# A change to a kernel

A Trainium2 kernel in Tile for eight cores. Each change is traced through the code before it is run; then its result is given, and at the end why.

## The inputs

From the reference program:

~~~python
kernel_name = 'mk_adaln_ffn_d1_seqx_r2_286705'
~~~

The reference program's inputs, by name, type and shape, before any split over the cores:

~~~text
x: bfloat16 [2, 2048, 512]
cond_1024: bfloat16 [2, 512]
L0_cond_Wx: bfloat16 [512, 512]
L0_cond_Wh: bfloat16 [512, 512]
L0_cond_b: bfloat16 [512]
L0_ffn_w1: bfloat16 [2048, 512]
L0_ffn_b1: bfloat16 [2048]
L0_ffn_w2: bfloat16 [512, 2048]
L0_ffn_b2: bfloat16 [512]
~~~

## The kernel

This version passes the check below.

~~~python
import ml_dtypes
import numpy as np
from contextlib import ExitStack
import concourse.bass as bass
import concourse.tile as tile
from concourse import libnrt, mybir
from concourse.replica_groups import get_dma_mask_from_physical
F32 = mybir.dt.float32
F16 = mybir.dt.float16
BF16 = mybir.dt.bfloat16
ALU = mybir.AluOpType
ACTF = mybir.ActivationFunctionType
AX = mybir.AxisListType
ENG = mybir.EngineType
W = 18
L = 8
S = W + L
TOWN = 256
C = TOWN // L
CC = C + 1
HC = -(-S // L)
NT = C + HC
NR = 2 * NT
PITCH = CC + 1
GROUP = [list(range(8))]
MAGIC = 12582912.0
TOL = 2.0 ** -8
def input_shard_spec():
    cores = ("core_a", "core_b", "hbm")
    return {"L0_ffn_w1": (cores, None), "L0_ffn_w2": (cores, None)}
def rank_tables():
    t = np.zeros((8, NR, 2 * NR + 24), np.float32)
    for r in range(8):
        halo = float(r > 0)
        for b in range(2):
            for c in range(C):
                t[r, b * C + c, b * NT + HC + c] = 1.0
            for c in range(HC):
                t[r, 2 * C + b * HC + c, b * NT + c] = halo
            t[r, 0, NR + b * NT:NR + b * NT + HC] = halo
            t[r, 0, NR + b * NT + HC:NR + (b + 1) * NT] = 1.0
        for i in range(24):
            t[r, i, 2 * NR + i] = 1.0 if i >= 8 else float(r == 0)
    return t.astype(ml_dtypes.bfloat16)
def to_first(arm):
    rank = arm.logical % 8
    phys = lambda n: libnrt.logical_to_physical_core_id(n, arm.node_id_4)
    first = phys(arm.logical - rank)
    masks = [get_dma_mask_from_physical(phys(arm.logical - rank + r), first) for r in range(8)]
    return rank, libnrt.PhysicalAddress.from_phys(first, node_id=arm.node_id_4), masks
def kernel(tc, ins, outs):
    nc = tc.nc
    x, cond = ins["x"], ins["cond_1024"]
    Wx, Wh, rb = ins["L0_cond_Wx"], ins["L0_cond_Wh"], ins["L0_cond_b"]
    w1, b1, w2, b2 = ins["L0_ffn_w1"], ins["L0_ffn_b1"], ins["L0_ffn_w2"], ins["L0_ffn_b2"]
    out = outs[0]
    es = ExitStack()
    with es:
        P = es.enter_context(tc.sbuf_pool(name="main", bufs=1))
        rn = ExitStack()
        R = rn.enter_context(tc.sbuf_pool(name="rnn", bufs=1, reuse_waits="tile"))
        hp = rn.enter_context(tc.sbuf_pool(name="hist", bufs=3, reuse_waits="tile"))
        pp = rn.enter_context(tc.psum_pool(name="ring", bufs=1))
        pop = pp.tile([128, 512], F32, name="pop")
        ring = [[None] * 3, [None] * 3]
        for i in (1, 0, 2):
            for b in range(2):
                ring[b][i] = pp.tile([128, 512], F32, name=f"ps{b}{i}")
        tpp = pp.tile([128, 512], F32, name="tpp")
        order_kept = ExitStack()
        order_kept.enter_context(tc.manual_schedule())
        tab_d = nc.inline_tensor(rank_tables(), name="rank_tables")
        eye_d = nc.inline_tensor(np.eye(128, dtype=np.float32), name="eye_f32")
        swap_d = nc.inline_tensor(np.roll(np.eye(128), 64, axis=0).astype(ml_dtypes.bfloat16), name="swap_bf16")
        J0 = (-S) % L
        xo = [R.tile([NR, J0, 512], BF16, name="xo0"), R.tile([NR, L - J0, 512], BF16, name="xo1")]
        tab = R.tile([NR, 2 * NR + 24], BF16, name="tab")
        wxs = R.tile([128, 4, 512], BF16, name="wxs")
        whs = R.tile([128, 4, 512], BF16, name="whs")
        small = R.tile([24, 128], BF16, name="small")
        zero = P.tile([128, 512], BF16, name="zero")
        nc.vector.memset(zero[:], 0.0)
        eye = P.tile([128, 128], F32, name="eye")
        eye255 = P.tile([128, 128], F32, name="eye255")
        biasT = R.tile([128, 4 * NR], F32, name="biasT")
        rbz = R.tile([128, 512], BF16, name="rbz")
        nc.gpsimd.memset(rbz[:], 0.0)
        maskz = R.tile([128, NR], BF16, name="maskz")
        nc.gpsimd.memset(maskz[:], 0.0)
        nc.scalar.dma_start(out=wxs[:], in_=Wx[:, :].rearrange("(k p) h -> p k h", p=128))
        apid = nc.scalar.partition_id()
        nc.scalar.dma_start(out=tab[:], in_=tab_d[bass.ds(apid, 1), :, :].rearrange("o p f -> (o p) f"))
        nc.gpsimd.dma_start(out=rbz[0:1, :], in_=rb[:].unsqueeze(0))
        nc.gpsimd.dma_start(out=small[0:8, :], in_=cond[:, :].rearrange("b (k p) -> (b k) p", p=128))
        nc.gpsimd.dma_start(out=small[8:24, :], in_=b1[:].rearrange("(m p) -> m p", p=128))
        pid = nc.sync.partition_id()
        xv = x[:, :, :].rearrange("b (c j) d -> b c (j d)", j=L)
        hoff = nc.s_assert_within(pid * C - HC * (pid > 0), 0, 7 * C)
        def load_x(part, lo, hi):
            for p0, n, off in ((0, C, pid * C), (2 * C, HC, hoff)):
                nc.sync.dma_start(out=xo[part][p0:p0 + 2 * n, :, :].rearrange("p j d -> p (j d)"),
                                  in_=xv[:, bass.ds(off, n), lo * 512:hi * 512])
        load_x(1, J0, L)
        load_x(0, 0, J0)
        nc.scalar.dma_start(out=whs[:], in_=Wh[:, :].rearrange("(k p) h -> p k h", p=128))
        act0 = R.tile([128, 1], F32, name="act0")
        nc.scalar.activation(act0[:], zero[:, 0:1], ACTF.Tanh)
        w1s = R.tile([128, 2, 512], BF16, name="w1s")
        nc.sync.dma_start(out=w1s[:], in_=w1[:, :].rearrange("(h p) d -> p h d", p=128))
        w2s = P.tile([128, 1024], BF16, name="w2s")
        for h in range(2):
            nc.sync.dma_start(out=w2s[h * 64:(h + 1) * 64, :], in_=w2[:, h * 1024:(h + 1) * 1024])
        nc.sync.dma_start(out=eye[:], in_=eye_d[:, :])
        swap = P.tile([128, 128], BF16, name="swap")
        nc.sync.dma_start(out=swap[:], in_=swap_d[:, :])
        b2s = P.tile([128, 512], BF16, name="b2s")
        nc.sync.dma_start(out=b2s[:], in_=b2[:].unsqueeze(0).broadcast_to([128, 512]))
        xr = P.tile([128, 4, 512], BF16, name="xr")
        for b in range(2):
            nc.sync.dma_start(out=xr[:, 2 * b:2 * b + 2, :], in_=x[b, bass.ds(pid * TOWN, TOWN), :].rearrange(
                "(g p) d -> p g d", p=128))
        xT = [R.tile([128, 4, NR], BF16, name=f"xT{i}") for i in range(3)]
        xw = R.tile([128, L, 4, 2, NT], F32, name="xw")
        h0c = R.tile([128, 4, NR], BF16, name="h0c")
        b1T = P.tile([128, 16], F32, name="b1T")
        hfin = P.tile([128, L, 2, 4, PITCH], F16, name="hfin")
        hwarm = P.tile([128, 2, 4, PITCH], F16, name="hwarm")
        eyeh = P.tile([128, 128], F16, name="eyeh")
        eyeb = P.tile([128, 128], BF16, name="eyeb")
        nc.gpsimd.memset(h0c[:], 0.0)
        pieces = [(g, lo, lo + 256) for g in range(4) for lo in (0, 256)]
        gath = [P.tile([128, 8, hi - lo], BF16, name=f"gath{g}{lo}") for g, lo, hi in pieces]
        for b in range(2):
            for i in range(3):
                for rep in range(1 + (i < 2) + (b > i)):
                    nc.tensor.matmul(ring[b][i][:], lhsT=zero[:, 0:128], rhs=zero[:], start=True, stop=True,
                                     skip_group_check=True)
        order = [(s - S) % L for s in range(L)]
        tbank = lambda i: {1: ring[0][0], 2: ring[0][1]}.get(i, tpp)
        pbank = lambda i: {0: ring[1][1], 1: ring[1][0]}.get(i, pop)
        def turn(i):
            t = tbank(i)
            xs = xo[0][:, order[i], :] if order[i] < J0 else xo[1][:, order[i] - J0, :]
            for k in range(4):
                nc.tensor.matmul(t[:, k * NR:(k + 1) * NR], lhsT=xs[:, k * 128:(k + 1) * 128],
                                 rhs=tab[:, 0:NR], start=True, stop=True, skip_group_check=True)
            v = t[:, 0:4 * NR].rearrange("p (k t) -> p k t", k=4)
            if i == 0:
                nc.vector.tensor_copy(xT[i % 3][:], v)
            else:
                nc.scalar.copy(xT[i % 3][:], v)
        def project(i):
            j = order[i]
            t = pbank(i)
            for m in range(4):
                o = t[:, m * NR:(m + 1) * NR]
                ms = slice(m * 128, (m + 1) * 128)
                for k in range(4):
                    nc.tensor.matmul(o, lhsT=wxs[:, k, ms], rhs=xT[i % 3][:, k, :], start=(k == 0), stop=(k == 3 and j > 0),
                                     skip_group_check=True)
                if j == 0:
                    for k in range(4):
                        nc.tensor.matmul(o, lhsT=whs[:, k, ms], rhs=h0c[:, k, :], start=False, stop=(k == 3),
                                         skip_group_check=True)
            nc.vector.tensor_tensor(xw[:, j].rearrange("p m b t -> p (m b t)"), t[:, 0:4 * NR], biasT[:], ALU.add)
        def xslice(s, b, half):
            t = s - S
            j = t % L
            off = (t - j) // L + HC
            return xw[:, j, 2 * half:2 * half + 2, b, off:off + CC]
        def bank(s, b, half):
            return ring[b][(2 * s + half) % 3][:, 0:2 * CC].rearrange("p (m c) -> p m c", m=2)
        def prefill(s, b, half):
            nc.vector.tensor_copy(bank(s, b, half), xslice(s, b, half))
        def state(s, b):
            if s >= W:
                return hfin[:, s - W, b]
            if s == W - 1:
                return hwarm[:, b]
            return states[s, b][:]
        states = {}
        def step(s, b):
            if s < W - 1:
                states[s, b] = hp.tile([128, 4, PITCH], F16, name=f"h{b}")
            new = state(s, b)
            if s == 0:
                for half in range(2):
                    nc.scalar.activation(new[:, 2 * half:2 * half + 2, 1:], xslice(0, b, half), ACTF.Tanh)
            else:
                old = state(s - 1, b)
                for half in range(2):
                    for k2 in range(2):
                        for mm in range(2):
                            m = 2 * half + mm
                            for k in (2 * k2, 2 * k2 + 1):
                                nc.tensor.matmul(bank(s, b, half)[:, mm, :], lhsT=whs[:, k, m * 128:(m + 1) * 128],
                                                 rhs=old[:, k, 1:], start=False, stop=(k == 3), skip_group_check=True)
                    nc.scalar.activation(new[:, 2 * half:2 * half + 2, 1:], bank(s, b, half), ACTF.Tanh)
            if 0 < s < S - 1:
                prefill(s + 1, b, 0)
                prefill(s + 1, b, 1)
        msg1 = P.tile([128, 1], F16, name="msg1")
        m1 = P.tile([128, 1], F32, name="m1")
        s1 = P.tile([128, 1], F32, name="s1")
        i1 = P.tile([128, 1], F32, name="i1")
        red1 = P.tile([128, 1], F16, name="red1")
        q1a = P.tile([128, L, 2, 4, C], F16, name="q1a")
        q1 = P.tile([128, L, 2, 4, C], BF16, name="q1")
        shared = {}
        sc1 = P.tile([128, 16], F32, name="sc1")
        bq1 = P.tile([128, 16], F32, name="bq1")
        r1 = P.tile([128, 16], F32, name="r1")
        def first_scales(st):
            sw1 = wall1[:, :, 1024:1028].bitcast(F32)
            nc.vector.tensor_scalar(sc1[:].rearrange("p (r h) -> p r h", r=8), sw1, st[:], None, ALU.mult)
            yield
            nc.vector.reciprocal(r1[:], sc1[:])
            yield
            nc.vector.tensor_tensor(bq1[:], b1T[:], r1[:], ALU.mult)
            yield
            nc.vector.tensor_scalar(bq1[:], bq1[:], MAGIC, MAGIC, ALU.add, ALU.subtract)
            yield
            nc.vector.tensor_tensor(bq1[:], bq1[:], sc1[:], ALU.mult)
            yield
        def early_max():
            nc.vector.tensor_reduce(msg1[:], hfin[:, 0, 0, :, 2:], AX.XY, ALU.max)
            shared["g1"] = global_max(msg1[:], 1, "g1", 0.0, F16)
        def early_reduce():
            nc.vector.tensor_reduce(red1[:], shared["g1"][:], AX.X, ALU.max)
        def early_spread():
            nc.tensor.matmul(pop[:, 0:128], lhsT=red1[:].broadcast_to([128, 128]), rhs=eyeh[:], start=True, stop=True,
                             skip_group_check=True)
        def early_scale():
            nc.vector.tensor_reduce(m1[:], pop[:, 0:128], AX.X, ALU.max)
        def early_step():
            nc.vector.tensor_scalar(s1[:], m1[:], 1e-8, 1.0 / 255.0, ALU.max, ALU.mult)
        def early_inverse():
            nc.vector.reciprocal(i1[:], s1[:])
        def q_first(eng, lo, hi, b0=0, b1=2):
            eng.tensor_scalar(q1a[:, lo:hi, b0:b1].rearrange("p j b k c -> p (j b k) c"),
                              hfin[:, lo:hi, b0:b1, :, 2:].rearrange("p j b k c -> p (j b k) c"), i1[:], 1024.0,
                              ALU.mult, ALU.add)
        def q_second(lo, hi):
            nc.vector.tensor_scalar(q1[:, lo:hi].rearrange("p j b k c -> p (j b k c)"),
                                    q1a[:, lo:hi].rearrange("p j b k c -> p (j b k c)"), 1024.0, 1024.0, ALU.max,
                                    ALU.subtract)
        msgw1 = R.tile([128, 1024 + 4], BF16, name="msgw1")
        msgw2 = P.tile([128, 1024 + 256], BF16, name="msgw2")
        wall1 = P.tile([128, 8, 1024 + 4], BF16, name="wall1")
        wall2 = P.tile([128, 8, 1024 + 256], BF16, name="wall2")
        am = P.tile([128, 4], F32, name="am")
        amb = P.tile([128, 1], BF16, name="amb")
        w2row = P.tile([128, 128], F32, name="w2row")
        w2sw = msgw2[:, 1024:1280].bitcast(F32)
        m1536 = P.tile([128, 1], F32, name="m1536")
        nc.gpsimd.memset(m1536[:], -1536.0)
        c1024 = P.tile([128, 1], F32, name="c1024")
        nc.gpsimd.memset(c1024[:], 1024.0)
        inv = P.tile([128, 4], F32, name="inv")
        sw = P.tile([128, 4], F32, name="sw")
        w1q = R.tile([128, 2, 512], F16, name="w1q")
        w2q = P.tile([128, 1024], F16, name="w2q")
        pm = P.tile([128, 8], F32, name="pm")
        def piece_max(i, src):
            nc.vector.tensor_reduce(pm[:, i:i + 1], src, AX.X, ALU.max, apply_absolute_value=True)
        def row_scale(lo, hi, n):
            nc.vector.tensor_scalar(sw[0:n, lo:hi], am[0:n, lo:hi], 1e-8, 1.0 / 127.0, ALU.max, ALU.mult)
            nc.vector.reciprocal(inv[0:n, lo:hi], sw[0:n, lo:hi])
        def w1_max(i):
            piece_max(i, w1s[:, i // 2, (i % 2) * 256:(i % 2) * 256 + 256])
        def w1_turn(hh):
            t = tpp[:].bitcast(F16).rearrange("p (k f) -> p k f", k=4)
            for k in range(4):
                nc.tensor.transpose(t[:, k, hh * 128:(hh + 1) * 128], w1q[:, hh, k * 128:(k + 1) * 128], eyeh[:])
        def w1_out(hh, k):
            c = k * 256 + hh * 128
            nc.vector.tensor_scalar(msgw1[:, c:c + 128], tpp[:].bitcast(F16)[:, c:c + 128], 1536.0, None, ALU.subtract)
        def gather(dst, src, stream):
            with tc.collective(replica_groups=GROUP, shared_outs=[dst], sems=1, stream=stream) as cc:
                inc = cc.remote_dma_broadcast_einops(dst, src, remote_sem=cc.sems[0], repeat="R p f -> S p R f")
                cc.wait_inc(cc.sems[0], inc, acquire=[dst])
        def w1_send():
            nc.vector.tensor_copy(msgw1[:, 1024:1028].bitcast(F32), sw[:, 0:2])
            gather(wall1[:], msgw1[:], "w1")
        def global_max(msgt, n, name, floor, dtype=F32):
            allm = P.tile([128, 8 * n + n], dtype, name=f"allm{name}")
            nc.gpsimd.memset(allm[:, 8 * n:], floor)
            gather(allm[:, 0:8 * n].rearrange("p (r n) -> p r n", r=8), msgt, name)
            return allm
        def w2_max(i):
            piece_max(4 + i, w2s[:, i * 256:(i + 1) * 256])
        def w2_combine():
            nc.vector.tensor_reduce(amb[:], pm[:, 4:8], AX.X, ALU.max)
        def w2_spread():
            nc.tensor.matmul(pop[:, 0:128], lhsT=amb[:].broadcast_to([128, 128]), rhs=eyeb[:], start=True, stop=True,
                             skip_group_check=True)
            nc.tensor.matmul(pop[:, 128:129], lhsT=swap[:], rhs=amb[:], start=True, stop=True, skip_group_check=True)
        def w2_row():
            nc.vector.tensor_copy(w2row[:], pop[:, 0:128])
            nc.vector.tensor_tensor(am[:, 2:3], pop[:, 128:129], amb[:], ALU.max)
        def w2_step():
            nc.vector.tensor_tensor(w2row[:, 0:64], w2row[:, 0:64], w2row[:, 64:128], ALU.max)
            nc.vector.tensor_scalar(sw[:, 2:3], am[:, 2:3], 1e-8, 1.0 / 127.0, ALU.max, ALU.mult)
        def w2_inverse():
            nc.vector.reciprocal(inv[:, 2:3], sw[:, 2:3])
            nc.vector.tensor_scalar(w2sw[:, 0:64], w2row[:, 0:64], 1e-8, 1.0 / 127.0, ALU.max, ALU.mult)
        def w2_inverses(i):
            nc.vector.reciprocal(w2sw[:, 64 + 16 * i:80 + 16 * i], w2sw[:, 16 * i:16 * i + 16])
        def w2_quant():
            for q in range(2):
                nc.gpsimd.tensor_scalar(w2q[:, q * 512:(q + 1) * 512], w2s[:, q * 512:(q + 1) * 512], inv[:, 2:3], 1536.0,
                                        ALU.mult, ALU.add)
        def w2_turn():
            t = tpp[:].bitcast(F16)
            for f in range(8):
                nc.tensor.transpose(t[:, f * 128:(f + 1) * 128], w2q[:, f * 128:(f + 1) * 128], eyeh[:])
        def w2_out(q):
            nc.scalar.activation(msgw2[:, q * 512:(q + 1) * 512], tpp[:].bitcast(F16)[:, q * 512:(q + 1) * 512],
                                 ACTF.Identity, bias=m1536[:])
        def w1_max_all():
            nc.vector.tensor_reduce(am[:, 0:2], pm[:, 0:4].rearrange("p (h i) -> p h i", h=2), AX.X, ALU.max)
            nc.vector.tensor_scalar(sw[:, 0:2], am[:, 0:2], 1e-8, 1.0 / 127.0, ALU.max, ALU.mult)
        def w1_quant():
            nc.vector.reciprocal(inv[:, 0:2], sw[:, 0:2])
            for hh in range(2):
                nc.gpsimd.tensor_scalar(w1q[:, hh, :], w1s[:, hh, :], inv[:, hh:hh + 1], 1536.0, ALU.mult, ALU.add)
        w1_outs = [lambda hh=hh, k=k: w1_out(hh, k) for hh in range(2) for k in range(4)]
        middle = {7: [w1_outs[0]], 8: [w1_outs[2]], 9: [w1_outs[4]], 10: [w1_outs[6]], 12: [w2_spread], 13: [w2_step],
                  S - 5: [early_reduce], S - 4: [early_spread], S - 3: [early_step]}
        extra = {
            1: [lambda: w1_max(0), lambda: w1_max(1), lambda: nc.gpsimd.tensor_copy(eyeh[:], eye[:]),
                lambda: nc.gpsimd.tensor_copy(eyeb[:], eye[:]),
                lambda: nc.gpsimd.tensor_scalar(eye255[:], eye[:], 1.0 / 255.0, None, ALU.mult)],
            2: [lambda: w1_max(2), lambda: w1_max(3)],
            3: [w1_max_all, lambda: w2_max(0)],
            4: [w1_quant, lambda: w2_max(1)],
            5: [lambda: w2_max(2), lambda: w2_max(3)],
            6: [lambda: w1_turn(0)],
            7: [lambda: w1_turn(1), w1_outs[1]],
            8: [w1_outs[3]],
            9: [w1_outs[5]],
            10: [w1_outs[7], w1_send],
            11: [w2_combine],
            12: [w2_row],
            13: [w2_inverse],
            14: [lambda: w2_inverses(0)],
            15: [lambda: w2_inverses(1)],
            16: [lambda: w2_inverses(2)],
            17: [lambda: w2_inverses(3)],
            W: [w2_quant],
            S - 4: [early_scale],
            S - 3: [early_inverse, lambda: q_first(nc.gpsimd, 2, 4)],
            S - 2: [lambda: q_first(nc.vector, 0, 2), lambda: q_second(0, 2)],
        }
        nc.vector.tensor_copy(maskz[0:1, :], tab[0:1, NR:2 * NR])
        notfirst = P.tile([1, 1], F32, name="notfirst")
        nc.gpsimd.tensor_copy(notfirst[:], tab[0:1, NR:NR + 1])
        turn(0)
        for m in range(4):
            nc.tensor.matmul(pop[:, m * NR:(m + 1) * NR], lhsT=rbz[:, m * 128:(m + 1) * 128], rhs=maskz[:], start=True,
                             stop=True, skip_group_check=True)
        nc.scalar.copy(biasT[:], pop[:, 0:4 * NR])
        turn(1)
        project(0)
        project(1)
        for b in range(2):
            for half in range(2):
                prefill(1, b, half)
        nc.tensor.matmul(pop[:, 0:24], lhsT=small[:], rhs=tab[0:24, 2 * NR:2 * NR + 24], start=True, stop=True)
        nc.vector.tensor_copy(h0c[:].rearrange("p k (b t) -> p k b t", b=2)[:, :, :, HC],
                              pop[:, 0:8].rearrange("p (b k) -> p k b", b=2))
        nc.vector.tensor_copy(b1T[:], pop[:, 8:24])
        turn(2)
        for s in range(S):
            step(s, 0)
            if s + 3 < L:
                turn(s + 3)
            if s + 2 < L:
                project(s + 2)
            if s == W:
                early_max()
            for f in middle.get(s, []):
                f()
            step(s, 1)
            for f in extra.get(s, []):
                f()
        w2_turn()
        w2_out(0)
        w2_out(1)
        fscale = first_scales(s1)
        q_first(nc.vector, 4, 6)
        next(fscale)
        q_second(2, 4)
        next(fscale)
        q_second(4, 6)
        next(fscale)
        q_first(nc.vector, 6, 7)
        q_first(nc.vector, 7, 8, 0, 1)
        q_first(nc.vector, 7, 8, 1, 2)
        next(fscale)
        q_second(6, 8)
        next(fscale)
        rn.close()
        ffn = ExitStack()
        fp = ffn.enter_context(tc.psum_pool(name="ffn", bufs=6, reuse_waits="tile"))
        gp = ffn.enter_context(tc.psum_pool(name="gmx", bufs=1, reuse_waits="tile"))
        F = ffn.enter_context(tc.sbuf_pool(name="ffns", bufs=1, reuse_waits="tile"))
        wp = ffn.enter_context(tc.sbuf_pool(name="work", bufs=2, reuse_waits="tile"))
        warm = gp.tile([128, 512], F32, name="warm")
        def keep_warm(n):
            for i in range(n):
                nc.tensor.matmul(warm[:], lhsT=zero[:, 0:128], rhs=zero[:], start=True, stop=True,
                                 skip_group_check=True)
        def scales(col, name, tp):
            st = P.tile([128, 1], F32, name=f"s{name}")
            iv = P.tile([128, 1], F32, name=f"i{name}")
            nc.tensor.matmul(tp[:], lhsT=col.broadcast_to([128, 128]), rhs=eye255[:], start=True, stop=True)
            nc.vector.tensor_reduce(st[:], tp[:], AX.X, ALU.max)
            nc.vector.reciprocal(iv[:], st[:])
            return st, iv
        lall = P.tile([128, 1], F32, name="lall")
        msg2 = P.tile([128, 4], F32, name="msg2")
        dmax = P.tile([128, 1], F32, name="dmax")
        lmax = P.tile([128, 4], F32, name="lmax")
        dv = F.tile([128, 8, C], F32, name="dv")
        def late_max(i):
            nc.vector.tensor_reduce(lmax[:, i:i + 1], hfin[:, 2 * i:2 * i + 2, :, :, 2:].rearrange(
                "p j b m c -> p (j b m) c"), AX.XY, ALU.max)
        def misfit():
            nc.vector.tensor_reduce(dmax[:], dv[:].rearrange("p g c -> p (g c)"), AX.X, ALU.max,
                                    apply_absolute_value=True)
            nc.vector.tensor_reduce(lall[:], lmax[:], AX.X, ALU.max)
            nc.vector.tensor_scalar(lall[:], lall[:], m1[:], 2.0, ALU.is_gt, ALU.mult)
            nc.vector.tensor_scalar(msg2[:, 3:4], dmax[:], 1.0 / TOL, lall[:], ALU.mult, ALU.max)
        h1 = F.tile([128, 16, 512], F32, name="h1")
        vmax = P.tile([128, 17], F32, name="vmax")
        def mm1(pf, fb, k, lo=0, hi=512):
            r, hh = fb // 2, fb % 2
            nc.tensor.matmul(pf[:, lo:hi], lhsT=wall1[:, r, k * 256 + hh * 128:k * 256 + hh * 128 + 128],
                             rhs=q1[:, lo // 64:hi // 64, :, k, :], start=(k == 0), stop=(k == 3))
        vv = P.tile([128, 15], F32, name="vv")
        def relu1(pf, fb, lo=0, hi=512):
            nc.scalar.activation(h1[:, fb, lo:hi], pf[:, lo:hi], ACTF.Relu, bias=bq1[:, fb:fb + 1],
                                 scale=sc1[:, fb:fb + 1])
        def max1(pf, col, lo=0, hi=512):
            nc.vector.tensor_reduce(vmax[:, col:col + 1], pf[:, lo:hi], AX.X, ALU.max)
        def out1(pf, fb, col):
            max1(pf, col)
            relu1(pf, fb)
        def vv_first(lo, hi):
            nc.vector.tensor_tensor(vv[:, lo:hi], vmax[:, lo:hi], sc1[:, lo:hi], ALU.mult)
            nc.vector.tensor_tensor(vv[:, lo:hi], vv[:, lo:hi], bq1[:, lo:hi], ALU.add)
        sw2 = wall2[:, :, 1024:1152].bitcast(F32)
        sw2f = P.tile([128, 512], F32, name="sw2f")
        ub = P.tile([128, 512], F32, name="ub")
        def w2_bias():
            nc.gpsimd.tensor_copy(sw2f[:].rearrange("p (r h) -> p r h", r=8), sw2)
            nc.gpsimd.tensor_tensor(ub[:].rearrange("p (r h) -> p r h", r=8), b2s[:].rearrange("p (r h) -> p r h", r=8),
                                    wall2[:, :, 1152:1280].bitcast(F32), ALU.mult)
        def boundary():
            nc.gpsimd.tensor_tensor(dv[:], hwarm[:, :, :, 2:].rearrange("p b m c -> p (b m) c"),
                                    hfin[:, L - 1, :, :, 1:CC].rearrange("p b m c -> p (b m) c"), ALU.subtract)
        between = {
            13: [lambda: vv_first(0, 14)],
        }
        boundary()
        for i in range(4):
            late_max(i)
        misfit()
        gather(wall2[:], msgw2[:], "w2")
        w2_bias()
        pfs = [fp.tile([128, 512], F32, name="pf") for _ in range(4)]
        for lo in (0, 256):
            for fb in range(4):
                for k in range(4):
                    mm1(pfs[fb], fb, k, lo, lo + 256)
        for fb in range(4):
            out1(pfs[fb], fb, fb)
        for fb in range(4, 14):
            pf = fp.tile([128, 512], F32, name="pf")
            for k in range(4):
                mm1(pf, fb, k)
            out1(pf, fb, fb)
            for f in between.get(fb, []):
                f()
        tails = [(14, 0, 512), (15, 0, 256), (15, 256, 512)]
        for col, (fb, lo, hi) in enumerate(tails):
            pf = fp.tile([128, 512], F32, name="pf")
            for k in range(4):
                mm1(pf, fb, k, lo, hi)
            max1(pf, 14 + col, lo, hi)
            relu1(pf, fb, lo, hi)
            if col == 0:
                nc.gpsimd.tensor_scalar(vv[:, 14:15], vmax[:, 14:15], sc1[:, 14:15], bq1[:, 14:15], ALU.mult, ALU.add)
        nc.vector.tensor_reduce(msg2[:, 0:1], vv[:], AX.X, ALU.max)
        nc.vector.tensor_scalar(msg2[:, 1:3], vmax[:, 15:17], sc1[:, 15:16], bq1[:, 15:16], ALU.mult, ALU.add)
        allm2 = global_max(msg2[:], 4, "g2", 1e-8)
        keep_warm(9)
        red2 = P.tile([128, 1], F32, name="red2")
        allm2v = allm2[:].rearrange("p (r n) -> p r n", n=4)
        nc.vector.tensor_reduce(red2[:], allm2v[:, :, 0:3], AX.XY, ALU.max)
        s2, i2 = scales(red2[:], "2", gp.tile([128, 128], F32, name="gm"))
        keep_warm(4)
        q2 = F.tile([128, 4, 16, 128], BF16, name="q2")
        dred = P.tile([128, 1], F32, name="dred")
        xb = F.tile([128, 4, 512], F32, name="xb")
        bq2 = P.tile([128, 512], F32, name="bq2")
        def quant2(g):
            b, c0 = g // 2, g % 2
            qas = [wp.tile([128, 4, 16, 8], F16, name=f"qa{q}") for q in range(4)]
            def first(q, lo=0, hi=4):
                src = h1[:, 4 * q + lo:4 * q + hi, :].rearrange("p f (j b c) -> p f b c j", j=L, b=2)[
                    :, :, b, c0 * 16:c0 * 16 + 16, :]
                if q % 2 == 0:
                    nc.vector.tensor_scalar(qas[q][:, lo:hi], src, i2[:], 1024.0, ALU.mult, ALU.add)
                else:
                    nc.scalar.activation(qas[q][:, lo:hi], src, ACTF.Identity, bias=c1024[:], scale=i2[:])
            def second(q, lo=0, hi=4):
                nc.vector.tensor_scalar(q2[:, g, 4 * q + lo:4 * q + hi, :],
                                        qas[q][:, lo:hi].rearrange("p f c j -> p f (c j)"), 1024.0, None, ALU.subtract)
            first(1)
            first(3)
            if g == 0:
                first(0, 0, 2)
                first(0, 2, 4)
                second(0, 0, 2)
                second(0, 2, 4)
            else:
                first(0)
                second(0)
            first(2)
            second(1)
            second(2)
            second(3)
        def mm2(po, qs, lo=0, hi=512):
            for fb in range(16):
                c = (fb % 8) * 128 + fb // 8 * 64
                nc.tensor.matmul(po[:, lo:hi], lhsT=qs[:, fb, :], rhs=wall2[:, lo // 64:hi // 64, c:c + 64],
                                 start=(fb == 0), stop=(fb == 15))
        def out2(po, i):
            g, lo, hi = pieces[i]
            ot = wp.tile([128, 512], F32, name="ot")
            nc.vector.scalar_tensor_tensor(out=ot[:, lo:hi], in0=po[:, lo:hi], scalar=s2[:], in1=sw2f[:, lo:hi],
                                           op0=ALU.mult, op1=ALU.mult)
            nc.vector.tensor_tensor(gath[i][:, 0, :], ot[:, lo:hi], xb[:, g, lo:hi], ALU.add)
        def store(dst, src):
            st = nc.sync.dma_start(out=dst, in_=src).ins
            tc.declare_no_dep(st, group="stores", reason="the stores write disjoint blocks of the output")
            tc.add_to_no_dep_group("stores", st)
        def deliver():
            with tc.collective(replica_groups=GROUP, shared_outs=[t[:, 1:, :] for t in gath], sems=len(pieces),
                               stream="out") as cc:
                for arm in tc.SwitchCoreId([ENG.Pool, ENG.SP], n=512):
                    rank, pa, masks = to_first(arm)
                    if rank == 0:
                        cc.wait_entry_barrier(synchronizes=[])
                    for i, (g, lo, hi) in enumerate(pieces):
                        if rank > 0:
                            cc.remote_dma(gath[i][:, rank, :], gath[i][:, 0, :], remote_sem=cc.sems[i], pid=pa.pnc,
                                          routing_id=pa.rid, dma_engine_mask=masks[rank])
                            continue
                        cc.wait_inc(cc.sems[i], sum(bin(m).count("1") for m in masks[1:]), acquire=[gath[i][:, 1:, :]])
                        store(out[g // 2, :, lo:hi].rearrange("(r h p) d -> h p r d", r=8, p=128)[g % 2], gath[i][:])
        flag = P.tile([1, 1], mybir.dt.int32, name="flag")
        def verdict():
            tp = gp.tile([128, 128], F32, name="gm")
            nc.tensor.matmul(tp[:], lhsT=dred[:].broadcast_to([128, 128]), rhs=eye[:], start=True, stop=True)
            nc.vector.tensor_reduce(dred[:], tp[:], AX.X, ALU.max)
            nc.vector.tensor_scalar(flag[:], dred[0:1, :], 1.0, notfirst[:], ALU.is_le, ALU.max)
        quant2(0)
        def second_bias(st, iv):
            nc.vector.tensor_scalar(bq2[:], ub[:], iv[:], MAGIC, ALU.mult, ALU.add)
            nc.vector.tensor_scalar(bq2[:], bq2[:], MAGIC, st[:], ALU.subtract, ALU.mult)
            nc.vector.tensor_tensor(bq2[:], bq2[:], sw2f[:], ALU.mult)
        second_bias(s2, i2)
        nc.vector.tensor_tensor(xb[:, 0, :], xr[:, 0, :], bq2[:], ALU.add)
        for g in range(1, 4):
            nc.gpsimd.tensor_tensor(xb[:, g, :], xr[:, g, :], bq2[:], ALU.add)
        for i, (g, lo, hi) in enumerate(pieces):
            po = fp.tile([128, 512], F32, name="pf")
            mm2(po, q2[:, g], lo, hi)
            if i == 2:
                nc.vector.tensor_reduce(dred[:], allm2v[:, 0:8, 3], AX.X, ALU.max)
            if g < 3 and lo == 0:
                quant2(g + 1)
            out2(po, i)
        verdict()
        order_kept.close()
        deliver()
        fits = nc.values_load(flag[:])
        ffn.close()
        def in_sequence():
            fb_pool = ExitStack()
            Q = fb_pool.enter_context(tc.sbuf_pool(name="seq", bufs=1))
            QP = fb_pool.enter_context(tc.psum_pool(name="seqp", bufs=1))
            T, BLK = 2048, 32
            wx = Q.tile([128, 4, 512], BF16, name="wx2")
            wh = Q.tile([128, 4, 512], BF16, name="wh2")
            rbb = Q.tile([128, 4], BF16, name="rbb")
            rbt = Q.tile([128, 4], F32, name="rbt")
            h0 = Q.tile([128, 4, 2], BF16, name="h0")
            eyeb = Q.tile([64, 64], BF16, name="eyeb")
            nc.sync.dma_start(out=wx[:], in_=Wx[:, :].rearrange("(k p) h -> p k h", p=128))
            nc.sync.dma_start(out=wh[:], in_=Wh[:, :].rearrange("(k p) h -> p k h", p=128))
            for m in range(4):
                nc.sync.dma_start(out=rbb[:, m:m + 1], in_=rb[m * 128:(m + 1) * 128].unsqueeze(1))
                for b in range(2):
                    nc.sync.dma_start(out=h0[:, m, b:b + 1], in_=cond[b, m * 128:(m + 1) * 128].unsqueeze(1))
            nc.vector.tensor_copy(rbt[:], rbb[:])
            nc.vector.tensor_copy(eyeb[:], eye[0:64, 0:64])
            hs = Q.tile([128, T * 8], F16, name="hs")
            hprev = Q.tile([128, 4, 2], F16, name="hprev")
            add0 = Q.tile([128, 4, 2], F32, name="add0")
            mx = Q.tile([128, 1], F32, name="mx")
            mb = Q.tile([128, 1], F32, name="mb")
            mx2 = Q.tile([128, 1], F32, name="mx2")
            nc.vector.memset(hprev[:], 0.0)
            nc.vector.memset(mx[:], 1e-8)
            nc.vector.memset(mx2[:], 1e-8)
            z = [QP.tile([128, 4, 2], F32, name=f"z{i}") for i in range(2)]
            pa = QP.tile([128, 512], F32, name="pa")
            pb = [QP.tile([128, 512], F32, name=f"pb{i}") for i in range(2)]
            def recur(zt, w, rhs):
                for m in range(4):
                    for k in range(4):
                        nc.tensor.matmul(zt[:, m, :], lhsT=w[:, k, m * 128:(m + 1) * 128], rhs=rhs[:, k, :],
                                         start=(k == 0), stop=(k == 3))
            recur(z[0], wh, h0)
            nc.vector.tensor_copy(add0[:], z[0][:])
            xin = Q.tile([2 * BLK, 512], BF16, name="xin")
            xt = Q.tile([128, 4, 2 * BLK], BF16, name="xt")
            xwb = Q.tile([128, 4, 2, BLK], F32, name="xwb")
            hb = Q.tile([128, BLK, 4, 2], F16, name="hb")
            pre = [Q.tile([128, 4, 2], F32, name=f"pre{i}") for i in range(2)]
            with tc.For_i(0, T // BLK, 1) as i:
                for b in range(2):
                    nc.sync.dma_start(out=xin[b * BLK:(b + 1) * BLK, :], in_=x[b, bass.ds(i * BLK, BLK), :])
                for k in range(4):
                    nc.tensor.matmul(pa[:, k * 64:(k + 1) * 64], lhsT=xin[:, k * 128:(k + 1) * 128], rhs=eyeb[:],
                                     start=True, stop=True)
                nc.vector.tensor_copy(xt[:].rearrange("p k t -> p (k t)"), pa[:, 0:256])
                for m in range(4):
                    for k in range(4):
                        nc.tensor.matmul(pb[0][:, m * 64:(m + 1) * 64], lhsT=wx[:, k, m * 128:(m + 1) * 128],
                                         rhs=xt[:, k, :], start=(k == 0), stop=(k == 3))
                for m in range(4):
                    nc.vector.tensor_scalar(xwb[:, m].rearrange("p b t -> p (b t)"), pb[0][:, m * 64:(m + 1) * 64],
                                            rbt[:, m:m + 1], None, ALU.add)
                nc.vector.tensor_tensor(xwb[:, :, :, 0], xwb[:, :, :, 0], add0[:], ALU.add)
                nc.vector.memset(add0[:], 0.0)
                for t in range(BLK):
                    zt = z[t % 2]
                    recur(zt, wh, hprev if t == 0 else hb[:, t - 1])
                    nc.vector.tensor_tensor(pre[t % 2][:], zt[:], xwb[:, :, :, t], ALU.add)
                    nc.scalar.activation(hb[:, t], pre[t % 2][:], ACTF.Tanh)
                nc.vector.tensor_copy(hprev[:], hb[:, BLK - 1])
                flat = hb[:].rearrange("p t k b -> p (t k b)")
                nc.vector.tensor_reduce(mb[:], flat, AX.X, ALU.max)
                nc.vector.tensor_tensor(mx[:], mx[:], mb[:], ALU.max)
                nc.vector.tensor_copy(hs[:, bass.ds(i * BLK * 8, BLK * 8)], flat)
            st1, iv1 = scales(mx[:], "1s", pa[:, 0:128])
            for _ in first_scales(st1):
                pass
            hx = Q.tile([128, 16, 512], F32, name="hx")
            qh = Q.tile([128, 512], F16, name="qh")
            qx = Q.tile([128, 4, 512], BF16, name="qx")
            def hidden(i):
                hv = hs[:, bass.ds(i * 2048, 2048)].rearrange("p (t k b) -> p k b t", k=4, b=2)
                for k in range(4):
                    nc.vector.tensor_scalar(qh[:].rearrange("p (b t) -> p b t", b=2), hv[:, k], iv1[:], 1024.0,
                                            ALU.mult, ALU.add)
                    nc.vector.tensor_scalar(qx[:, k], qh[:], 1024.0, 1024.0, ALU.max, ALU.subtract)
                for fb in range(16):
                    pf = pb[fb % 2]
                    for k in range(4):
                        c = k * 256 + fb % 2 * 128
                        nc.tensor.matmul(pf[:], lhsT=wall1[:, fb // 2, c:c + 128], rhs=qx[:, k], start=(k == 0),
                                         stop=(k == 3))
                    nc.scalar.activation(hx[:, fb], pf[:], ACTF.Relu, bias=bq1[:, fb:fb + 1], scale=sc1[:, fb:fb + 1])
            with tc.For_i(0, 8, 1) as i:
                hidden(i)
                for q in range(4):
                    nc.vector.tensor_reduce(mb[:], hx[:, 4 * q:4 * q + 4].rearrange("p f t -> p (f t)"), AX.X, ALU.max)
                    nc.vector.tensor_tensor(mx2[:], mx2[:], mb[:], ALU.max)
            st2, iv2 = scales(mx2[:], "2s", pa[:, 0:128])
            second_bias(st2, iv2)
            qa = Q.tile([128, 16, 128], F16, name="qa")
            qb = Q.tile([128, 16, 128], BF16, name="qb")
            xg = Q.tile([128, 512], BF16, name="xg")
            ot = Q.tile([128, 512], F32, name="ots")
            ob = Q.tile([128, 512], BF16, name="obs")
            with tc.For_i(0, 8, 1) as i:
                hidden(i)
                for g in range(4):
                    rows = bass.ds(i * 256 + g % 2 * 128, 128)
                    nc.sync.dma_start(out=xg[:], in_=x[g // 2, rows, :])
                    nc.vector.tensor_scalar(qa[:], hx[:, :, g * 128:(g + 1) * 128], iv2[:], 1024.0, ALU.mult, ALU.add)
                    nc.vector.tensor_scalar(qb[:], qa[:], 1024.0, None, ALU.subtract)
                    mm2(pa, qb)
                    nc.vector.scalar_tensor_tensor(out=ot[:], in0=pa[:], scalar=st2[:], in1=sw2f[:], op0=ALU.mult,
                                                   op1=ALU.mult)
                    nc.vector.tensor_tensor(ot[:], ot[:], bq2[:], ALU.add)
                    nc.vector.tensor_tensor(ob[:], ot[:], xg[:], ALU.add)
                    nc.sync.dma_start(out=out[g // 2, rows, :], in_=ob[:])
            fb_pool.close()
        with tc.If(fits == 0):
            in_sequence()
~~~

## The check

Each version is built for the chip and then run in the instruction-level simulator with its race detector on. The run must end, and the outputs must be finite and agree with the reference within bounds. A version can fail by a data race, a semaphore race, a deadlock, NaN or inf, wrong values, a read of memory that it has not written, or a refusal by the build. The simulator fills memory that was never written with NaN and refuses most reads of bytes that still belong to an earlier tile. Tile gives a tile its slot at its first write; tiles of one tag take their slots in the order in which the code first writes them, while other ready work may be reordered; a deadlock over slots is found when the kernel is built.

## Change 1, to the kernel above

~~~diff
--- before.py
+++ after.py
@@ -12,7 +12,7 @@
 ACTF = mybir.ActivationFunctionType
 AX = mybir.AxisListType
 ENG = mybir.EngineType
-W = 18
+W = 17
 L = 8
 S = W + L
 TOWN = 256
@@ -33,10 +33,10 @@
     for r in range(8):
         halo = float(r > 0)
         for b in range(2):
-            for c in range(C):
-                t[r, b * C + c, b * NT + HC + c] = 1.0
-            for c in range(HC):
-                t[r, 2 * C + b * HC + c, b * NT + c] = halo
+            for c in range(NT):
+                src = c if r else c - HC
+                if src >= 0:
+                    t[r, b * NT + src, b * NT + c] = 1.0
             t[r, 0, NR + b * NT:NR + b * NT + HC] = halo
             t[r, 0, NR + b * NT + HC:NR + (b + 1) * NT] = 1.0
         for i in range(24):
@@ -59,7 +59,7 @@
         P = es.enter_context(tc.sbuf_pool(name="main", bufs=1))
         rn = ExitStack()
         R = rn.enter_context(tc.sbuf_pool(name="rnn", bufs=1, reuse_waits="tile"))
-        hp = rn.enter_context(tc.sbuf_pool(name="hist", bufs=3, reuse_waits="tile"))
+        hp = rn.enter_context(tc.sbuf_pool(name="hist", bufs=4, reuse_waits="tile"))
         pp = rn.enter_context(tc.psum_pool(name="ring", bufs=1))
         pop = pp.tile([128, 512], F32, name="pop")
         ring = [[None] * 3, [None] * 3]
@@ -73,7 +73,8 @@
         eye_d = nc.inline_tensor(np.eye(128, dtype=np.float32), name="eye_f32")
         swap_d = nc.inline_tensor(np.roll(np.eye(128), 64, axis=0).astype(ml_dtypes.bfloat16), name="swap_bf16")
         J0 = (-S) % L
-        xo = [R.tile([NR, J0, 512], BF16, name="xo0"), R.tile([NR, L - J0, 512], BF16, name="xo1")]
+        parts = [(J0, L), (0, 2), (2, J0)]
+        xo = [R.tile([NR, hi - lo, 512], BF16, name=f"xo{lo}") for lo, hi in parts]
         tab = R.tile([NR, 2 * NR + 24], BF16, name="tab")
         wxs = R.tile([128, 4, 512], BF16, name="wxs")
         whs = R.tile([128, 4, 512], BF16, name="whs")
@@ -95,13 +96,9 @@
         nc.gpsimd.dma_start(out=small[8:24, :], in_=b1[:].rearrange("(m p) -> m p", p=128))
         pid = nc.sync.partition_id()
         xv = x[:, :, :].rearrange("b (c j) d -> b c (j d)", j=L)
-        hoff = nc.s_assert_within(pid * C - HC * (pid > 0), 0, 7 * C)
-        def load_x(part, lo, hi):
-            for p0, n, off in ((0, C, pid * C), (2 * C, HC, hoff)):
-                nc.sync.dma_start(out=xo[part][p0:p0 + 2 * n, :, :].rearrange("p j d -> p (j d)"),
-                                  in_=xv[:, bass.ds(off, n), lo * 512:hi * 512])
-        load_x(1, J0, L)
-        load_x(0, 0, J0)
+        hoff = nc.s_assert_within(pid * C - HC * (pid > 0), 0, 7 * C - HC)
+        for t, (lo, hi) in zip(xo, parts):
+            nc.sync.dma_start(out=t[:].rearrange("p j d -> p (j d)"), in_=xv[:, bass.ds(hoff, NT), lo * 512:hi * 512])
         nc.scalar.dma_start(out=whs[:], in_=Wh[:, :].rearrange("(k p) h -> p k h", p=128))
         act0 = R.tile([128, 1], F32, name="act0")
         nc.scalar.activation(act0[:], zero[:, 0:1], ACTF.Tanh)
@@ -121,18 +118,17 @@
                 "(g p) d -> p g d", p=128))
         xT = [R.tile([128, 4, NR], BF16, name=f"xT{i}") for i in range(3)]
         xw = R.tile([128, L, 4, 2, NT], F32, name="xw")
-        h0c = R.tile([128, 4, NR], BF16, name="h0c")
+        h0c = R.tile([128, 4, 2], BF16, name="h0c")
         b1T = P.tile([128, 16], F32, name="b1T")
         hfin = P.tile([128, L, 2, 4, PITCH], F16, name="hfin")
         hwarm = P.tile([128, 2, 4, PITCH], F16, name="hwarm")
         eyeh = P.tile([128, 128], F16, name="eyeh")
         eyeb = P.tile([128, 128], BF16, name="eyeb")
-        nc.gpsimd.memset(h0c[:], 0.0)
         pieces = [(g, lo, lo + 256) for g in range(4) for lo in (0, 256)]
         gath = [P.tile([128, 8, hi - lo], BF16, name=f"gath{g}{lo}") for g, lo, hi in pieces]
         for b in range(2):
             for i in range(3):
-                for rep in range(1 + (i < 2) + (b > i)):
+                for rep in range(1 + (i + b < 2)):
                     nc.tensor.matmul(ring[b][i][:], lhsT=zero[:, 0:128], rhs=zero[:], start=True, stop=True,
                                      skip_group_check=True)
         order = [(s - S) % L for s in range(L)]
@@ -140,7 +136,7 @@
         pbank = lambda i: {0: ring[1][1], 1: ring[1][0]}.get(i, pop)
         def turn(i):
             t = tbank(i)
-            xs = xo[0][:, order[i], :] if order[i] < J0 else xo[1][:, order[i] - J0, :]
+            xs = next(t[:, order[i] - lo, :] for t, (lo, hi) in zip(xo, parts) if lo <= order[i] < hi)
             for k in range(4):
                 nc.tensor.matmul(t[:, k * NR:(k + 1) * NR], lhsT=xs[:, k * 128:(k + 1) * 128],
                                  rhs=tab[:, 0:NR], start=True, stop=True, skip_group_check=True)
@@ -160,28 +156,48 @@
                                      skip_group_check=True)
                 if j == 0:
                     for k in range(4):
-                        nc.tensor.matmul(o, lhsT=whs[:, k, ms], rhs=h0c[:, k, :], start=False, stop=(k == 3),
-                                         skip_group_check=True)
+                        nc.tensor.matmul(o.rearrange("p (b t) -> p b t", b=2)[:, :, HC], lhsT=whs[:, k, ms],
+                                         rhs=h0c[:, k, :], start=False, stop=(k == 3), skip_group_check=True)
             nc.vector.tensor_tensor(xw[:, j].rearrange("p m b t -> p (m b t)"), t[:, 0:4 * NR], biasT[:], ALU.add)
         def xslice(s, b, half):
             t = s - S
             j = t % L
             off = (t - j) // L + HC
             return xw[:, j, 2 * half:2 * half + 2, b, off:off + CC]
+        together = range(1, L - 2)
+        def both(s, half):
+            return ring[half][(2, 0, 1)[(s - 1) % 3]][:, 0:4 * CC].rearrange("p (m b c) -> p m b c", m=2, b=2)
         def bank(s, b, half):
             return ring[b][(2 * s + half) % 3][:, 0:2 * CC].rearrange("p (m c) -> p m c", m=2)
         def prefill(s, b, half):
             nc.vector.tensor_copy(bank(s, b, half), xslice(s, b, half))
+        def prefill_both(s, half):
+            t = s - S
+            off = (t - t % L) // L + HC
+            nc.vector.tensor_copy(both(s, half), xw[:, t % L, 2 * half:2 * half + 2, :, off:off + CC])
+        def step_both(s):
+            new, old = pair(s), pair(s - 1)
+            for half in range(2):
+                for k2 in range(2):
+                    for mm in range(2):
+                        m = 2 * half + mm
+                        for k in (2 * k2, 2 * k2 + 1):
+                            nc.tensor.matmul(both(s, half)[:, mm], lhsT=whs[:, k, m * 128:(m + 1) * 128],
+                                             rhs=old[:, :, k, 1:], start=False, stop=(k == 3), skip_group_check=True)
+                nc.scalar.activation(new[:, :, 2 * half:2 * half + 2, 1:].rearrange("p b m c -> p m b c"), both(s, half),
+                                     ACTF.Tanh)
+        def pair(s):
+            if s >= W:
+                return hfin[:, s - W]
+            if s == W - 1:
+                return hwarm[:]
+            if s not in states:
+                states[s] = hp.tile([128, 2, 4, PITCH], F16, name="h")
+            return states[s][:]
         def state(s, b):
-            if s >= W:
-                return hfin[:, s - W, b]
-            if s == W - 1:
-                return hwarm[:, b]
-            return states[s, b][:]
+            return pair(s)[:, b]
         states = {}
         def step(s, b):
-            if s < W - 1:
-                states[s, b] = hp.tile([128, 4, PITCH], F16, name=f"h{b}")
             new = state(s, b)
             if s == 0:
                 for half in range(2):
@@ -196,7 +212,7 @@
                                 nc.tensor.matmul(bank(s, b, half)[:, mm, :], lhsT=whs[:, k, m * 128:(m + 1) * 128],
                                                  rhs=old[:, k, 1:], start=False, stop=(k == 3), skip_group_check=True)
                     nc.scalar.activation(new[:, 2 * half:2 * half + 2, 1:], bank(s, b, half), ACTF.Tanh)
-            if 0 < s < S - 1:
+            if together[-1] < s < S - 1:
                 prefill(s + 1, b, 0)
                 prefill(s + 1, b, 1)
         msg1 = P.tile([128, 1], F16, name="msg1")
@@ -345,8 +361,7 @@
             13: [w2_inverse],
             14: [lambda: w2_inverses(0)],
             15: [lambda: w2_inverses(1)],
-            16: [lambda: w2_inverses(2)],
-            17: [lambda: w2_inverses(3)],
+            16: [lambda: w2_inverses(2), lambda: w2_inverses(3)],
             W: [w2_quant],
             S - 4: [early_scale],
             S - 3: [early_inverse, lambda: q_first(nc.gpsimd, 2, 4)],
@@ -363,25 +378,35 @@
         turn(1)
         project(0)
         project(1)
-        for b in range(2):
-            for half in range(2):
-                prefill(1, b, half)
+        for half in range(2):
+            prefill_both(1, half)
         nc.tensor.matmul(pop[:, 0:24], lhsT=small[:], rhs=tab[0:24, 2 * NR:2 * NR + 24], start=True, stop=True)
-        nc.vector.tensor_copy(h0c[:].rearrange("p k (b t) -> p k b t", b=2)[:, :, :, HC],
+        nc.vector.tensor_copy(h0c[:],
                               pop[:, 0:8].rearrange("p (b k) -> p k b", b=2))
         nc.vector.tensor_copy(b1T[:], pop[:, 8:24])
         turn(2)
         for s in range(S):
-            step(s, 0)
+            if s in together:
+                step_both(s)
+                for half in range(2):
+                    if s + 1 in together:
+                        prefill_both(s + 1, half)
+            else:
+                step(s, 0)
             if s + 3 < L:
                 turn(s + 3)
             if s + 2 < L:
                 project(s + 2)
+            if s == together[-1]:
+                for b in range(2):
+                    for half in range(2):
+                        prefill(s + 1, b, half)
             if s == W:
                 early_max()
             for f in middle.get(s, []):
                 f()
-            step(s, 1)
+            if s not in together:
+                step(s, 1)
             for f in extra.get(s, []):
                 f()
         w2_turn()
~~~

### Trace

1. The hunks, in order:
- `W = 17`: S becomes 25, and everything derived from S follows.
- `rank_tables`: row selection for the x tile changes.
- `hist`: bufs 3 to 4, with one tag `h` of [128, 2, 4, PITCH] replacing `h0` and `h1`.
- `parts` and `xo`: three tiles. `load_x` is replaced by one DMA per tile, and the `hoff` bound changes.
- `h0c` shrinks from [128, 4, NR] to [128, 4, 2], and its gpsimd memset is removed.
- The repeat count of the zero matmuls on `ring` changes.
- `turn` picks its tile from `parts`.
- `project` writes only column HC of each b from the two-column `h0c`.
- New `together`, `both`, `prefill_both`, `step_both` and `pair`; `state` and `step` are rewritten on them.
- `w2_inverses(3)` moves to s = 16.
- The prologue prefill becomes `prefill_both(1, half)`, and the copy into `h0c` changes shape.
- The main loop is split on `together`.

2. Constants. S = 25, HC = ceil(25/8) = 4, NT = 36, NR = 72, PITCH = 34 and J0 = (-25) % 8 = 7. Previously S = 26, HC = 4 and J0 = 6. `order = [(s - S) % L ...]` is now [7, 0, 1, 2, 3, 4, 5, 6]; it was [6, 7, 0, 1, 2, 3, 4, 5]. The slice j = 0 has therefore moved from i = 2 to i = 1.

3. Tables and loads. Do the rows agree with the DMA? For r > 0, `hoff` = 32r - 4, and 36 chunks cover 32r-4 to 32r+31. The table maps row b*36+c to column b*36+c, which is an identity. For r = 0, `hoff` = 0 and src = c - 4, so chunk 0 lands in column 4 and columns 0..3 stay zero. The largest offset is 220, and 220+36 = 256 is exactly the number of chunks. The bound `7 * C - HC` = 220 holds it. Rows 32..35 of each b on rank 0 load real data and are multiplied by zero, so they are finite. This closes.

4. `turn`: order[0] = 7 lies in part (7, 8), order[1] = 0 and order[2] = 1 lie in (0, 2), and the rest lie in (2, 7). Every index has a tile and every tile is fully loaded. The generator's inner `t` does not disturb the outer `t`, because it is local to the generator expression.

5. `h0c`: who writes it, and when? The one remaining write is `nc.vector.tensor_copy(h0c[:], pop[:, 0:8].rearrange("p (b k) -> p k b", b=2))`. The former `nc.gpsimd.memset(h0c[:], 0.0)` is gone. The readers are the matmuls in `project(i)` under `if j == 0:`, with `rhs=h0c[:, k, :]`.

6. Prologue order as printed: `turn(0)`, the bias matmuls, `nc.scalar.copy(biasT...)`, `turn(1)`, `project(0)`, `project(1)`, two `prefill_both(1, half)`, the `small` matmul into `pop[:, 0:24]`, the copy into `h0c`, the copy into `b1T`, `turn(2)`.
`project(0)` has j = 7 and reads no `h0c`. `project(1)` has j = order[1] = 0. At m = 0, after four `wxs` matmuls, it issues `lhsT=whs[:, 0, ms], rhs=h0c[:, 0, :]`. The copy into `h0c` comes later in the program.

7. Can something move that copy ahead? The region is under `tc.manual_schedule()`, and dependencies are tracked from accesses in program order. A read followed by a write therefore makes the write wait for the read, not the reverse. No earlier line touches `h0c`. In the passing code j = 0 was i = 2, and `project(2)` ran inside the loop at s = 0, after the copy; the memset had also written the tile. Neither protection is left. The first j = 0 matmul reads a tile with no bytes written, on every core.

8. Operand form of that matmul: `o.rearrange("p (b t) -> p b t", b=2)[:, :, HC]` gives [128, 2] with step 36, and the moving operand has 2 columns, so the counts agree. Column HC of each b is the chunk t = 0, so the target is right. Only the contents of the operand are missing. If the read were let through as NaN, it would enter `xw[:, 0]` at column HC for both b, and from there the recurrence.

9. `both` banks: s = 1..5 uses index 2, 0, 1, 2, 0 of ring[half], with 4*33 = 132 fp32 columns, inside a bank. `turn(1)` uses ring[0][0], `turn(2)` ring[0][1], `project(0)` ring[1][1] and `project(1)` ring[1][0]. The first prefill of index 0 comes at s = 1, after `project(1)` has been read out. Index 1 is filled at s = 2, after `turn(2)` has been copied. Tile orders these by access.

10. Accumulate bits in those banks: each `start=True` of `turn` or `project` clears the whole bank's bits, as the Trainium skill's PSUM page states. Columns 0:132 may thus be clear at steps 2 and 3, and a prefill there would be overwritten. That would lose x terms early in the warm-up, which 14 or more later steps damp. It is a numerical worry and ranks below step 7.

11. Hand-over at s = 5: `prefill(6, b, half)` fills `bank(6, b, half)` at index 0 for half 0 and index 1 for half 1. `both(5)` sits at index (2,0,1)[4%3] = 0, and its tanh reads precede the prefill in program order. xw slice for s = 6: j = (6-25)%8 = 5 = order[6], projected at s = 4. For s = 7, j = 6 = order[7] is projected at s = 5 and prefilled at s = 6. Both are in time.

12. History slots: `pair(s)` creates one `h` tile per s for s < 16. A step needs s and s-1, and four slots suffice. Size is 544 B × 4 = 2176 B against 6 × 272 = 1632 B, a small growth. `pair(0)` is created by `step(0, 0)` and shared by `step(0, 1)`; together they write columns 1: for both b before step 1 reads them.

13. Extras: `w2_inverses(3)` at s = 16 precedes W = 17, where `w2_quant` runs. S-5 = 20 to S-2 = 23 all lie beyond W. No key of `extra` or `middle` collides: the largest numeric key is 16 and W is 17.

14. Weighing. The certain fault is `project(1)` reading `h0c` before its only write, on every schedule and every core, very early in the run. NaN downstream would be its consequence, and the bit question of step 10 comes later. The forecast is that the version fails as a read of memory that was never written.

Verdict before the run: it reads memory that it has not written, or goes out of bounds (chance of passing: 3 in 100).

### Result

The version read memory that it had not written, or went out of bounds.

~~~text
concourse.bass_interp.WorkerFailure: Worker process crashed during simulation: 1 (exit code 1), 2 (exit code 1), 3 (exit code 1), 4 (exit code 1), 5 (exit code 1), 6 (exit code 1), 7 (exit code 1), 8 (exit code 1)
Worker 1 raised RuntimeError: Attempt to read data for sbuf tensor h0c_187 (id: 29) accessed memory that's uninitialized
(The other workers' errors are in this exception's `raised`, and on stderr.)
~~~

## Trying a fix

Steps 5 to 7 already found this fault: `project(1)` has j = 0 and reads `h0c` before its only write. The message names that tile, `h0c_187`, as uninitialized on worker 1. The repair puts the `small` matmul and the copy before `project(1)`; restoring the memset would only drop the initial state.

~~~diff
--- before.py
+++ after.py
@@ -378,11 +378,11 @@
         turn(1)
         project(0)
-        project(1)
-        for half in range(2):
-            prefill_both(1, half)
         nc.tensor.matmul(pop[:, 0:24], lhsT=small[:], rhs=tab[0:24, 2 * NR:2 * NR + 24], start=True, stop=True)
         nc.vector.tensor_copy(h0c[:],
                               pop[:, 0:8].rearrange("p (b k) -> p k b", b=2))
         nc.vector.tensor_copy(b1T[:], pop[:, 8:24])
+        project(1)
+        for half in range(2):
+            prefill_both(1, half)
         turn(2)
         for s in range(S):
~~~

Both columns of `h0c` are now written before the j = 0 matmuls. `pop` is free there: `biasT` has been copied out and `project(2)` comes later. No tile or count is added. The remaining risk is numerical: cleared bits in ring indices 0 and 1 can drop x terms at steps 2 and 3, with the shorter warm-up left to damp them. The misfit test with its sequential fallback limits that. Chance of passing: 84 in 100.

The patched version passed the check.

The run confirms the new order: `h0c` is written before `project(1)` and the outputs agree with the reference. The patched version was not run on a chip. The patch cures the fault and keeps the two-column `h0c` and `W = 17`. The j = 0 projection waits for `small` and the copy from `pop` into `h0c`, as it did in the passing kernel. The pass does not show whether x terms are dropped at steps 2 and 3, or whether the sequential fallback ran.

## Why change 1 failed

The rule that decides is program order: dependencies follow the accesses in the order in which the code traces them, so outside a `For_i` loop a write traced after a read waits for it and cannot feed it. The cause comes from the message and the code. Before the change, order[2] was 0, and the memset and the copy both preceded `project(2)`. A chip would be harmed too (not run): the matmul would take leftover SBUF bytes as the initial-state term.

The trace in hindsight. The forecast was right, and steps 5 to 7 decided it. Step 10's worry about cleared accumulate bits rested on a guess at damping, and the failing run does not reach it. The patched version keeps the same banks and its result agrees with the reference; that shows the outcome is within bounds, not that no x term is lost.

To carry over. When a warm-up constant feeds a modular order, recompute which iteration takes the special slice, and check that its operand's first write still stands before that iteration, above all where an initialising memset is removed too.
